# A change to a kernel

A Trainium2 kernel in raw Bass. Each change is traced through the code before it is run; then its result is given, and at the end why.

## The inputs

The reference program's inputs, by name, type and shape:

~~~text
L0_attn_x: float32 [8, 512, 256]
L0_attn_qw: float32 [256, 256]
L0_attn_qb: float32 [256]
L0_attn_kw: float32 [256, 256]
L0_attn_vw: float32 [256, 256]
L0_attn_vb: float32 [256]
L0_attn_ow: float32 [256, 256]
L0_attn_ob: float32 [256]
L0_attn_lna_w: float32 [256]
L0_attn_lnb_w: float32 [256]
L0_attn_lnc_w: float32 [16]
L0_attn_lnd_w: float32 [16]
L0_attn_lqw: float32 [16, 16]
L0_attn_lqb: float32 [16]
L0_attn_lkw: float32 [16, 16]
L0_attn_lkb: float32 [16]
L0_attn_lvw: float32 [16, 16]
L0_attn_lvb: float32 [16]
L0_ffn_router_weight: float32 [32, 256]
L0_ffn_router_bias: float32 [32]
L0_ffn_gate_w: float32 [32, 128, 256]
L0_ffn_up_w: float32 [32, 128, 256]
L0_ffn_down_w: float32 [32, 256, 128]
L0_ffn_shared_gate_w: float32 [256, 256]
L0_ffn_shared_up_w: float32 [256, 256]
L0_ffn_shared_down_w: float32 [256, 256]
~~~

## The kernel

This version passes the check below. Parts that the changes do not touch are left out, as marked.

~~~python
from contextlib import ExitStack
import numpy as np
import concourse.bass as bass
from concourse import mybir
F32 = mybir.dt.float32
BF16 = mybir.dt.bfloat16
I32 = mybir.dt.int32
U16 = mybir.dt.uint16
U32 = mybir.dt.uint32
ALU = mybir.AluOpType
ACT = mybir.ActivationFunctionType
AX = mybir.AxisListType
P = 128
BATCH, CTX, D = 8, 512, 256
HEADS, HD = 16, 16
ROWS = 16
TOKENS = BATCH * CTX
TT = TOKENS // P
REST = (CTX - ROWS) // ROWS
E, I, TOPK = 32, 128, 4
GROUPS, GSIZE, TOPG = 4, 8, 2
PAIRS = TOKENS * TOPK
KC = D // P
EPS = 1e-5
MASKED = -1e30
ITERATIONS = 3
DIFF_LIMIT, DIFF_FACTOR = 0.01, 0.1
ROUTE_SCALE = 2.5
SLOT_TILES = 160
assert (PAIRS + E * (P - 1)) // P <= SLOT_TILES
GROUPS_OF_TILES = [(1, 9), (9, 17), (17, 25), (25, 32)]
POOL_GROUP = 2
OUT_GROUPS = [(0, 1), (1, 9), (9, 17), (17, 25), (25, 29), (29, 32)]
LOADS = 8
CODE = 0x800
HOTS = 8
N_CONSTS = 27
STEPS = 14
WEIGHT_PARTS = 2 * TOPK + 2
EXPERTS_AT = [0, 1, 2, 3, 4, 7, 8, 9, 10, 11]
SHARED_AT = [5, 12]
FED_AT = sorted(EXPERTS_AT + SHARED_AT)
DONE_AT = sorted(EXPERTS_AT + [s + 1 for s in SHARED_AT])
NEXP, NFED = len(EXPERTS_AT), len(FED_AT)
BODIES = SLOT_TILES // NEXP
RING = 5
LAG = 3
EIDS = 12
assert BODIES * len(SHARED_AT) == TT and NEXP % RING == 0
ATT_STEPS = 4 + 6 * ITERATIONS - 1 + 3
LOGIT_STEPS = [4 + 6 * it + 2 for it in range(ITERATIONS)]
TILES_AT = [0, 0, 8, 8, 8, 7] + [0] * (ATT_STEPS - 6)
ROUTED_AT = 5
assert sum(TILES_AT) == TT - 1 and TILES_AT[ROUTED_AT]
ROOTS = [1, 1, GROUPS_OF_TILES[0], GROUPS_OF_TILES[1], HEADS, GROUPS_OF_TILES[2], GROUPS_OF_TILES[3],
         *[HEADS] * ITERATIONS, 1]
ROW_PARTS = [("lna", D), ("lnb", D), ("ob", D), ("lqb", HD), ("lkb", HD), ("lvb", HD), ("lnc", HD),
             ("lnd", HD), ("bias", E)]
ROW_AT = {}
for _name, _n in ROW_PARTS:
    ROW_AT[_name] = (sum(n for _, n in ROW_PARTS[:len(ROW_AT)]), _n)
ROW_LEN = sum(n for _, n in ROW_PARTS)
def counted(table, step):
    body, s = divmod(step, STEPS)
    return body * len(table) + sum(x < s for x in table)
def wait_count(eng, sem, body, per_body, offset):
    if isinstance(body, int):
        if body * per_body + offset > 0:
            eng.wait_ge(sem, body * per_body + offset)
    else:
        assert per_body + offset > 0
        eng.wait_ge(sem, body * per_body + offset)
def build_program(nc, x, qkvo, gate_up, down, sh_gate_up, sh_down, router, rows, cols, local, out,
                  tokens_dram, pairs_dram):
    ctx = ExitStack()
    with ctx:
        def sb(name, shape, dt=F32):
            return ctx.enter_context(nc.sbuf_tensor(name, shape, dt))
        def sem(name):
            return ctx.enter_context(nc.semaphore(name))
        bank = [ctx.enter_context(nc.psum_tensor(f"bank{i}", [P, 512], F32)) for i in range(8)]
        gu_w = sb("gu_w", [P, E, KC, 2 * I])
        dn_w = sb("dn_w", [P, E, D])
        sgu_w = sb("sgu_w", [P, 2, KC, 2 * I])
        sdn_w = sb("sdn_w", [P, 2, D])
        x_sb = sb("x_sb", [P, TT, D])
# ... lines 87 to 90 left out
        ident = sb("ident", [P, P])
# ... lines 92 to 102 left out
        def row(name):
            a, n = ROW_AT[name]
            return row_sb[:, a:a + n]
        scratch = sb("scratch", [P, 4 * TOPK * D])
        def piece(k, n=1):
            return scratch[:, k * TT * E:(k + n) * TT * E]
# ... lines 109 to 125 left out
        loopb = sb("loopb", [P, 22 * D])
        def lb(k, n=1):
            return loopb[:, k * D:(k + n) * D]
        xg = lb(0, RING).rearrange("p (r d) -> p r d", d=D)
        more = work[:, 1:3, :].rearrange("p a n -> p (a n)")
        yb = [lb(5 + k) for k in range(RING)] + [more[:, k * D:(k + 1) * D] for k in range(NEXP - RING)]
        xs = lb(10, 2).rearrange("p (r d) -> p r d", d=D)
        xT = lb(12, 2).rearrange("p (r c t) -> p r c t", r=2, c=KC)
        silu = lb(14).rearrange("p (r i) -> p r i", r=2)
        hid = lb(15).rearrange("p (r i) -> p r i", r=2)
        hidT = lb(16).rearrange("p (r i) -> p r i", r=2)
        hotr = lb(0, 4).bitcast(BF16).rearrange("p (b r h) -> p b r h", b=2, h=HOTS)
        hotj = lb(11, 5).bitcast(BF16).rearrange("p (b j h) -> p b j h", b=2, h=HOTS)
        top8 = dn_w[:, 18, :].rearrange("p (t j) -> p t j", j=8)
        idx8 = dn_w[:, 19, :].bitcast(U32).rearrange("p (t j) -> p t j", j=8)
        slots = lb(7, 4)
        slot_f = slots[:, 0:TT * TOPK].rearrange("p (t k) -> p t k", k=TOPK)
        slot_i = slots[:, P:4 * P].bitcast(I32).rearrange("p (m n) -> p m n", m=3)
# ... lines 144 to 199 left out
        tables_ready = sem("tables_ready")
        gathered = [sem(f"gathered{k}") for k in range(RING)]
        scattered = [sem(f"scattered{k}") for k in range(NEXP)]
        shared_in = [sem(f"shared_in{k}") for k in range(2)]
        staged = sem("staged")
        x_turned = sem("x_turned")
        xT_ready = sem("xT_ready")
        gu_done = sem("gu_done")
        silu_done = sem("silu_done")
        hid_ready = sem("hid_ready")
        hid_turned = sem("hid_turned")
        hidT_ready = sem("hidT_ready")
        y_done = sem("y_done")
        y_ready = sem("y_ready")
        pairs_in = [sem(f"pairs_in{s}") for s in range(LOADS)]
        added = sem("added")
        tile_summed = sem("tile_summed")
        stored = sem("stored")
        turn_ps = [bank[0][:, 0:D].rearrange("p (c t) -> p c t", c=KC),
                   bank[1][:, 0:D].rearrange("p (c t) -> p c t", c=KC)]
        logit_ps = [bank[2], bank[3]]
        att_ps = bank[4:8]
        x_rest = x[:, ROWS:CTX, :].rearrange("b (q j) d -> b q (j d)", j=REST)
        out_rest = out[:, ROWS:CTX, :].rearrange("b (q j) d -> b q (j d)", j=REST)
        tok_tiles = tokens_dram.rearrange("(p t) d -> p t d", t=TT)
# ... lines 225 to 228 left out
        def _(sp):
            sp.dma_start(x_sb[:, 0, :], x[:, 0:ROWS, :]).then_inc(att_x_in, 16)
            sp.dma_start(row_sb[:, :], rows.to_broadcast([P, ROW_LEN])).then_inc(small_in, 16)
            sp.dma_start(rt_w[:, :, :], router).then_inc(small_in, 16)
            for g, (a, b) in enumerate(GROUPS_OF_TILES):
                sp.dma_start(x_sb[:, a:b, :].rearrange("p j d -> p (j d)"),
                             x_rest[:, :, (a - 1) * D:(b - 1) * D]).then_inc(x_in[g], 16)
            for n, t in enumerate(tile_order):
                if n == TT - 1:
                    for m in range(4):
                        e = slice(8 * m, 8 * m + 8)
                        sp.dma_start(gu_w[:, e], gate_up[:, e]).then_inc(expert_w_in, 16)
                    sp.dma_start(sgu_w[:, :, :, :], sh_gate_up).then_inc(expert_w_in, 16)
                    sp.dma_start(sdn_w[:, :, :], sh_down).then_inc(expert_w_in, 16)
                sp.wait_ge(xn_ready, n + 1)
                sp.dma_start(tok_tiles[:, t, :], xn[:, n % 4, :]).then_inc(tok_stored[n % 4], 16)
            sp.wait_ge(hot_ready, 2)
            for m in range(4):
                e = slice(8 * m, 8 * m + 8)
                sp.dma_start(dn_w[:, e], down[:, e]).then_inc(expert_w_in, 16)
            for s in range(4):
                sp.wait_ge(tok_stored[s], 16 * (TT // 4))
            sp.wait_ge(tables_ready, 1)
            for w in range(2):
                sp.dma_start(xs[:, w, :], tok_tiles[:, w, :]).then_inc(shared_in[w], 16)
            with sp.Fori(1, BODIES) as body:
                for w in range(2):
                    sp.wait_ge(x_turned, (body - 1) * NFED + counted(FED_AT, SHARED_AT[w]) + 1)
                    sp.dma_start(xs[:, w, :], tok_tiles[:, bass.ds(body * 2 + w, 1), :].rearrange("p a d -> p (a d)")
                                 ).then_inc(shared_in[w], 16)
            for k in range(NEXP):
                sp.wait_ge(scattered[k], 16 * BODIES)
            for t in range(TT):
                if t >= LOADS:
                    sp.wait_ge(tile_summed, t - LOADS + 1)
                sp.dma_start(load4[:, t % LOADS].rearrange("p k d -> p (k d)"), pair_tiles[:, t, :]
                             ).then_inc(pairs_in[t % LOADS], 16)
        @block.gpsimd
        def _(pool):
            made = [0]
            def const(ins):
                made[0] += 1
                ins.then_inc(consts_made, 1)
                pool.wait_ge(consts_made, made[0])
# ... lines 273 to 277 left out
            def inverse_root(what):
                rstds[0] += 1
                pool.wait_ge(var_ready, rstds[0])
                if what == HEADS:
                    pool.tensor_tensor(hst[:, 3, :], hst[:, 2, :], half[:, 0:HEADS], ALU.pow).then_inc(rstd_ready, 1)
                else:
                    a, b = (0, 1) if what == 1 else what
                    pool.tensor_tensor(rstd[:, a:b], var_e[:, a:b], half[:, a:b], ALU.pow).then_inc(rstd_ready, 1)
# ... lines 286 to 327 left out
            pool.wait_ge(tables_ready, 1)
            def gather(k, index):
                pool.indirect_dma_start(out=xg[:, k, :], out_offset=None, in_=tokens_dram,
                                        in_offset=bass.IndirectOffsetOnAxis(ap=index, axis=0)
                                        ).then_inc(gathered[k], 16)
            for k in range(RING):
                gather(k, tok_at[:, k:k + 1])
            def wait_before_dma(sem_, body, per_body, offset):
                wait_count(pool, sem_, body, per_body, offset)
                if not isinstance(body, int):
                    pool.sem_inc(pool_seq, 1)
            def scatter(body, u):
                back, column = divmod(u, NEXP)
                wait_before_dma(y_ready, body, NFED, counted(DONE_AT, back * STEPS + EXPERTS_AT[column]) + 1)
                pool.indirect_dma_start(out=pairs_dram,
                                        out_offset=bass.IndirectOffsetOnAxis(ap=stage_s[:, column:column + 1], axis=0),
                                        in_=yb[column], in_offset=None, bounds_check=PAIRS - 1,
                                        oob_is_err=False).then_inc(scattered[column], 16)
            def body_of(body, first, last):
                for u, step in enumerate(EXPERTS_AT):
                    k = u % RING
                    if k == 0:
                        wait_before_dma(staged, body, 4, 2 + 2 * (u // RING))
                    if not (last and u >= NEXP - RING):
                        wait_before_dma(x_turned, body, NFED, counted(FED_AT, step) + 1)
                        gather(k, stage_g[:, u:u + 1])
                    if not (first and u < LAG):
                        scatter(body, u - LAG)
            body_of(0, True, False)
            with pool.Fori(1, BODIES - 1) as body:
                body_of(body, False, False)
            body_of(BODIES - 1, False, True)
            for u in range(NEXP - LAG, NEXP):
                scatter(BODIES - 1, u)
        @block.scalar
        def _(act):
            act.dma_start(w4[:, :, :, :], qkvo).then_inc(attw_in, 16)
            act.dma_start(col_sb[:, :], cols).then_inc(attw_in, 16)
            act.dma_start(local_sb[:, :, :], local).then_inc(attw_in, 16)
            def normalise(n, t):
                if n >= 4:
                    act.wait_ge(tok_stored[n % 4], 16 * (n // 4))
                    act.wait_ge(xn_turned, n - 3)
                act.activation(xn[:, n % 4, :], x_sb[:, t, :], ACT.Identity, bias=shift[:, t:t + 1],
                               scale=rstd[:, t:t + 1]).then_inc(xn_ready, 1)
            def keep_turned(n):
                act.wait_ge(xn_turned, n + 1)
                if n >= 2:
                    act.wait_ge(logits_done, n - 1)
                act.activation(xnT[:, n % 2], turn_ps[n % 2], ACT.Copy).then_inc(xnT_ready, 1)
            def scores(a, b):
                for h in range(2):
                    lo, hi = max(a, 16 * h), min(b, 16 * h + 16)
                    if lo < hi:
                        act.activation(sc3[:, lo:hi, :], logit_ps[h][:, (lo - 16 * h) * E:(hi - 16 * h) * E]
                                       .rearrange("p (t e) -> p t e", e=E), ACT.Sigmoid).then_inc(scores_done, 1)
            def load_table(function):
                act.activation(table_out[:, :], half[:, 0:1], function)
# ... lines 386 to 414 left out
            load_table(ACT.Sigmoid)
            act.wait_ge(norm_ready, len(GROUPS_OF_TILES) + 1)
            normalise(n, 0)
            keep_turned(n)
            act.wait_ge(logits_done, TT)
            scores(0, 1)
            load_table(ACT.Silu)
            def keep_x(body, step):
                f = counted(FED_AT, step)
                wait_count(act, x_turned, body, NFED, f + 1)
                prev = FED_AT[(f - 2) % NFED] + (1 if FED_AT[(f - 2) % NFED] in SHARED_AT else 0)
                wait_count(act, gu_done, body, STEPS, (f - 2) // NFED * STEPS + prev + 1)
                act.activation(xT[:, f % 2], turn_ps[f % 2], ACT.Copy).then_inc(xT_ready, 1)
            def gate(body, step):
                wait_count(act, gu_done, body, STEPS, step + 1)
                wait_count(act, hid_ready, body, STEPS, step - 1)
                act.activation(silu[:, step % 2], bank[2 + step % 2][:, 0:I], ACT.Silu).then_inc(silu_done, 1)
            def stage(body, h):
                for k in range(RING):
                    wait_count(act, gathered[k], body, 16 * 2, 16 * h if not isinstance(body, int) or body else 0)
                    wait_count(act, scattered[h * RING + k], body, 16, 0)
                at, first = h * RING, body * NEXP + h * RING
                act.activation(stage_g[:, at:at + RING], tok_at[:, bass.ds(first + RING, RING)], ACT.Copy).then_inc(staged, 1)
                act.activation(stage_s[:, at:at + RING], pair_at[:, bass.ds(first, RING)], ACT.Copy).then_inc(staged, 1)
            def body_of(body, last):
                for step in range(STEPS):
                    gate(body, step)
                    if (step + 2) % STEPS in FED_AT and not (last and step + 2 >= STEPS):
                        keep_x(body, step + 2)
                    if step + 2 == EXPERTS_AT[NEXP // 2 - 1] and not (isinstance(body, int) and body == 0):
                        stage(body, 1)
                    if step + 2 == EXPERTS_AT[NEXP - 1] and not last:
                        stage(body + 1, 0)
            act.wait_ge(tables_ready, 1)
# ... lines 449 to 452 left out
            body_of(0, False)
            with act.Fori(1, BODIES - 1) as body:
                body_of(body, False)
            body_of(BODIES - 1, True)
            for g, (a, b) in enumerate(OUT_GROUPS):
                act.wait_ge(tile_summed, b)
                if g == 0:
                    act.dma_start(out[:, 0:ROWS, :], x_sb[:, 0, :]).then_inc(stored, 16)
                else:
                    act.dma_start(out_rest[:, :, (a - 1) * D:(b - 1) * D],
                                  x_sb[:, a:b, :].rearrange("p j d -> p (j d)")).then_inc(stored, 16)
            act.wait_ge(stored, 16 * len(OUT_GROUPS))
        @block.tensor
        def _(pe):
            pe.wait_ge(consts_made, 3)
            pe.wait_ge(small_in, 32)
            def turn(n):
                pe.wait_ge(xn_ready, n + 1)
                if n >= 2:
                    pe.wait_ge(xnT_ready, n - 1)
                for c in range(KC):
                    ins = pe.transpose(turn_ps[n % 2][:, c, :], xn[:, n % 4, c * P:(c + 1) * P], ident[:, :])
                ins.then_inc(xn_turned, 1)
            def logits(n, t):
                pe.wait_ge(xnT_ready, n + 1)
                o = logit_ps[t // 16][:, (t % 16) * E:(t % 16 + 1) * E]
                for c in range(KC):
                    ins = pe.matmul(o, xnT[:, n % 2, c, :], rt_w[:, c, :], start=(c == 0), stop=(c == KC - 1),
                                    skip_group_check=True)
                ins.then_inc(logits_done, 1)
            step, turned = [0], [0]
            def after_dve():
                for _ in range(TILES_AT[step[0]]):
                    n = turned[0]
                    turn(n)
                    if n:
                        logits(n - 1, tile_order[n - 1])
                    turned[0] += 1
                if step[0] == ROUTED_AT:
                    logits(TT - 2, tile_order[TT - 2])
                step[0] += 1
                pe.wait_ge(att_ready, step[0])
# ... lines 495 to 555 left out
            after_dve()
            pe.matmul(att_ps[2][:, 0:1], ones_f[:, :], dsum[:, 0:1], start=True, stop=True).then_inc(att_pe, 1)
            after_dve()
            for c in range(KC):
# ... lines 560 to 577 left out
            turns = TT * TOPK // (2 * HOTS)
            def codes(i, first=False, last=False):
                for b in range(2):
                    pe.wait_ge(pairs_hot, i * 2 + b + 1)
                    for h in range(HOTS):
                        ins = pe.matmul(bank[0][:, 0:SLOT_TILES], hotr[:, b, :, h], hotj[:, b, :, h],
                                        start=(first and b == h == 0), stop=(last and b == 1 and h == HOTS - 1))
                    ins.then_inc(pairs_used, 1)
# ... lines 586 to 590 left out
            for c in range(2):
                ins = pe.matmul(bank[1][0:1, c * P:(c + 1) * P], ecol[:, c:c + 1], ident[:, :], start=True, stop=True)
            ins.then_inc(eid_turned, 1)
            pe.wait_ge(tables_ready, 1)
            pe.wait_ge(expert_w_in, 160)
            def turn_x(body, step):
                f = counted(FED_AT, step)
                s = step % STEPS
                if s in SHARED_AT:
                    w = SHARED_AT.index(s)
                    src = xs[:, w, :]
                    wait_count(pe, shared_in[w], body, 16, 16 * (step // STEPS + 1))
                else:
                    u = EXPERTS_AT.index(s) + step // STEPS * NEXP
                    src = xg[:, u % RING, :]
                    wait_count(pe, gathered[u % RING], body, 16 * NEXP // RING, 16 * (u // RING + 1))
                wait_count(pe, xT_ready, body, NFED, f - 1)
                for c in range(KC):
                    ins = pe.transpose(turn_ps[f % 2][:, c, :], src[:, c * P:(c + 1) * P], ident[:, :])
                ins.then_inc(x_turned, 1)
            def gate_up_of(body, step, eid):
                half_ = step in [s + 1 for s in SHARED_AT]
                f = counted(FED_AT, step - half_)
                if not half_:
                    wait_count(pe, xT_ready, body, NFED, f + 1)
                wait_count(pe, hid_ready, body, STEPS, step - 1)
                for c in range(KC):
                    if eid is None:
                        w = sgu_w[:, int(half_), c, :]
                    else:
                        w = gu_w[:, bass.ds(eid, 1), c, :].rearrange("p a i -> p (a i)")
                    ins = pe.matmul(bank[2 + step % 2][:, 0:2 * I], xT[:, f % 2, c, :], w, start=(c == 0),
                                    stop=(c == KC - 1))
                ins.then_inc(gu_done, 1)
            def turn_hid(body, step):
                wait_count(pe, hid_ready, body, STEPS, step + 1)
                wait_count(pe, hidT_ready, body, STEPS, step - 1)
                pe.transpose(bank[4 + step % 2][:, 0:P], hid[:, step % 2], ident[:, :]).then_inc(hid_turned, 1)
            def down_of(body, step, eid):
                s = step % STEPS
                first, second = s in SHARED_AT, s - 1 in SHARED_AT
                m = counted(DONE_AT, step)
                wait_count(pe, hidT_ready, body, STEPS, step + 1)
                if not second:
                    wait_count(pe, y_ready, body, NFED, m - 1)
                if eid is None:
                    w = sdn_w[:, int(second), :]
                else:
                    w = dn_w[:, bass.ds(eid, 1), :].rearrange("p a d -> p (a d)")
                ins = pe.matmul(bank[6 + m % 2][:, 0:D], hidT[:, step % 2], w, start=not second, stop=not first)
                ins.then_inc(y_done, 1)
            def body_of(body, first, last):
                src = (eids[0:1, body, 0:NEXP] if isinstance(body, int)
                       else eids[0:1, bass.ds(body, 1), 0:NEXP].rearrange("p a n -> p (a n)"))
                _, ids = nc.values_load_multi_w_load_instructions(
                    src, engines=(mybir.EngineType.PE,), min_val=0, max_val=E - 1,
                    skip_runtime_bounds_check_because="clamped to E - 1 where the table is made")
                eid_of = {s: ids[u] for u, s in enumerate(EXPERTS_AT)}
                for step in range(STEPS):
                    gate_up_of(body, step, eid_of.get(step))
                    if (step + 2) % STEPS in FED_AT and not (last and step + 2 >= STEPS):
                        turn_x(body, step + 2)
                    if not (first and step < 1):
                        turn_hid(body, step - 1)
                    if not (first and step < 2):
                        down_of(body, step - 2, eid_of.get(step - 2))
            turn_x(0, 0)
            turn_x(0, 1)
            body_of(0, True, False)
            with pe.Fori(1, BODIES - 1) as body:
                body_of(body, False, False)
            body_of(BODIES - 1, False, True)
            turn_hid(BODIES - 1, STEPS - 1)
            down_of(BODIES - 1, STEPS - 2, None)
            down_of(BODIES - 1, STEPS - 1, None)
        @block.vector
        def _(dve):
            done = [0]
            def seq(ins):
                done[0] += 1
                ins.then_inc(dve_seq, 1)
                dve.wait_ge(dve_seq, done[0])
            roots = [0]
            def root():
                roots[0] += 1
                dve.wait_ge(rstd_ready, roots[0])
            def ask_root(a, b):
                dve.tensor_scalar(var_e[:, a:b], mv[:, a:b, 1:2].rearrange("p t a -> p (t a)"), EPS, None, ALU.add
                                  ).then_inc(var_ready, 1)
            def shifts(a, b):
                root()
                dve.scalar_tensor_tensor(shift[:, a:b], mv[:, a:b, 0:1].rearrange("p t a -> p (t a)"), -1.0,
                                         rstd[:, a:b], ALU.mult, ALU.mult).then_inc(norm_ready, 1)
            def statistics(g):
                a, b = GROUPS_OF_TILES[g]
# ... lines 686 to 698 left out
            def route(a, b):
                n = b - a
                TG = n * GROUPS
                dve.wait_ge(scores_done, 3 if a == 0 else 2)
                sel_ab = sel[:, a * E:b * E]
                sel3 = sel_ab.rearrange("p (t e) -> p t e", e=E)
# ... lines 705 to 722 left out
                def groups(k):
                    return small[:, k, 0:TG].rearrange("p (t g) -> p t g", g=GROUPS)
# ... lines 725 to 759 left out
            others = route(1, TT)
            def fill(parts):
                for _ in range(parts):
                    next(others, None)
            pes, exps = [0], [0]
            def to_pe(ins):
                ins.then_inc(att_ready, 1)
            def from_pe():
                pes[0] += 1
                dve.wait_ge(att_pe, pes[0])
            def by_scalar():
                pes[0] += 1
            dve.wait_ge(att_x_in, 16)
            x0 = x_sb[:, 0, :]
            def centred(dst, src):
                seq(dve.bn_stats(stats[:, 0, :], src))
                seq(dve.bn_aggr(mv[:, 0, :], stats[:, 0, :]))
                ask_root(0, 1)
                root()
                seq(dve.tensor_scalar(dst, src, mv[:, 0, 0:1], rstd[:, 0:1], ALU.subtract, ALU.mult))
# ... lines 780 to 812 left out
            def heads(ap):
                return ap.rearrange("p (h d) -> p h d", d=HD)
            def per_head(ap):
                return ap.unsqueeze(2).to_broadcast([P, HEADS, HD])
            def per_dim(ap):
                return ap.unsqueeze(1).to_broadcast([P, HEADS, HD])
            def head_norm(dst, ps, bias, weight, fill_wait):
                seq(dve.tensor_tensor(heads(at_c), heads(ps), per_dim(row(bias)), ALU.add))
                seq(dve.tensor_tensor(at_d, at_c, at_c, ALU.mult))
                seq(dve.tensor_reduce(hst[:, 0, :], heads(at_d), AX.X, ALU.add))
                dve.tensor_scalar(hst[:, 2, :], hst[:, 0, :], 1.0 / HD, EPS, ALU.mult, ALU.add).then_inc(var_ready, 1)
                fill_wait()
                root()
                seq(dve.tensor_tensor(heads(at_c), heads(at_c), per_head(hst[:, 3, :]), ALU.mult))
                return dve.tensor_tensor(heads(dst), heads(at_c), per_dim(row(weight)), ALU.mult)
# ... lines 828 to 843 left out
            def per_row(ap):
                return ap.unsqueeze(2).to_broadcast([P, HEADS, 32])
# ... lines 846 to 937 left out
            codes_b = code_u[:, :].bitcast(BF16)
            def hot_pairs(i, first=False):
                for b in range(2):
                    if not first:
                        dve.wait_ge(pairs_used, i * 2 + b - 1)
                    g = (slice(b * HOTS, b * HOTS + HOTS) if first else bass.ds(i * (2 * HOTS) + b * HOTS, HOTS))
                    def by(column, n):
                        return column.unsqueeze(1).to_broadcast([P, n, HOTS])
                    dve.tensor_tensor(hotr[:, b], iota_b[:, 0:P, :], by(slot_b[:, 0, g], P), ALU.is_equal
                                      ).then_inc(rows_hot, 1)
                    dve.tensor_tensor(hotj[:, b], iota_b[:, :, :], by(slot_b[:, 1, g], SLOT_TILES), ALU.is_equal)
                    dve.wait_ge(rows_hot, i * 2 + b + 1)
                    dve.tensor_tensor(hotr[:, b], hotr[:, b], by(codes_b[:, g], P), ALU.mult).then_inc(pairs_hot, 1)
            hot_pairs(0, first=True)
            with dve.Fori(1, TT * TOPK // (2 * HOTS)) as i:
# ... lines 953 to 964 left out
            hot_score = cnt.rearrange("p (t e) -> p t e", e=E)
            def weights(part):
                k, reduce = divmod(part, 2)
                if k < TOPK and not reduce:
# ... lines 969 to 971 left out
                elif not reduce:
                    seq(dve.tensor_reduce(sum4, wts[:, :, :], AX.X, ALU.add))
                    seq(dve.tensor_scalar(sum4, sum4, 1e-20, None, ALU.add))
                else:
                    seq(dve.reciprocal(sum4, sum4))
                    seq(dve.tensor_scalar(sum4, sum4, ROUTE_SCALE, None, ALU.mult))
                    seq(dve.tensor_tensor(wts[:, :, :], wts[:, :, :],
                                          sum4.unsqueeze(2).to_broadcast([P, TT, TOPK]), ALU.mult))
            def hidden(body, step):
                wait_count(dve, silu_done, body, STEPS, step + 1)
                wait_count(dve, hid_turned, body, STEPS, step - 1)
                dve.tensor_tensor(hid[:, step % 2], silu[:, step % 2], bank[2 + step % 2][:, I:2 * I], ALU.mult
                                  ).then_inc(hid_ready, 1)
            def keep_hid(body, step):
                wait_count(dve, hid_turned, body, STEPS, step + 1)
                wait_count(dve, y_done, body, STEPS, step - 1)
                dve.tensor_copy(hidT[:, step % 2], bank[4 + step % 2][:, 0:P]).then_inc(hidT_ready, 1)
            def keep_y(body, step):
                s = step % STEPS
                if s in SHARED_AT:
                    return
                m = counted(DONE_AT, step)
                wait_count(dve, y_done, body, STEPS, step + 1)
                ps = bank[6 + m % 2][:, 0:D]
                if s - 1 in SHARED_AT:
                    w = SHARED_AT.index(s - 1) + 2 * (step // STEPS)
                    if isinstance(body, int):
                        xt = x_sb[:, 2 * body + w, :]
                    else:
                        xt = x_sb[:, bass.ds(body * 2 + w, 1), :].rearrange("p a d -> p (a d)")
                    dve.tensor_tensor(xt, ps, xt, ALU.add).then_inc(y_ready, 1)
                else:
                    u = EXPERTS_AT.index(s)
                    wait_count(dve, scattered[u], body, 16, 16 * (step // STEPS))
                    dve.tensor_copy(yb[u], ps).then_inc(y_ready, 1)
            def body_of(body, first):
                for step in range(STEPS):
                    hidden(body, step)
                    if not (first and step < 1):
                        keep_hid(body, step - 1)
                    if not (first and step < 2):
                        keep_y(body, step - 2)
                    if first and 1 <= step <= WEIGHT_PARTS:
                        weights(step - 1)
# ... lines 1016 to 1019 left out
            keep_y(BODIES - 1, STEPS - 2)
            keep_y(BODIES - 1, STEPS - 1)
            for t in range(0, TT, 2):
                for k in range(TOPK):
                    for tile in (t, t + 1):
                        if k == 0:
                            dve.wait_ge(pairs_in[tile % LOADS], 16 * (tile // LOADS + 1))
                        else:
                            dve.wait_ge(added, t * (TOPK - 1) + (k - 1) * 2 + tile - t + 1)
                        ins = dve.scalar_tensor_tensor(x_sb[:, tile, :], load4[:, tile % LOADS, k, :],
                                                       wts[:, tile, k:k + 1], x_sb[:, tile, :], ALU.mult, ALU.add)
                        ins.then_inc(added if k < TOPK - 1 else tile_summed, 1)
def kernel(**inputs):
    import concourse.bacc as bacc
    from concourse.bass_utils import run_bass_kernel_spmd
    a = {n.replace("L0_attn_", "").replace("L0_ffn_", ""): np.asarray(v) for n, v in inputs.items()}
    def chunked(w):
        w = w.reshape(*w.shape[:-2], -1, P, w.shape[-1])
        return np.ascontiguousarray(np.moveaxis(w, -2, 0))
# ... lines 1039 to 1042 left out
    arrays = {
# ... lines 1044 to 1052 left out
        "in_local": np.ascontiguousarray(
            np.stack([np.tile(a[n].T, (P // HD, 1)) for n in ("lqw", "lkw", "lvw")], axis=1)),
    }
    nc = bacc.Bacc("TRN2", target_bir_lowering=False, num_devices=1)
    args = [nc.dram_tensor(n, v.shape, mybir.dt.from_np(v.dtype), kind="ExternalInput").ap()
            for n, v in arrays.items()]
    out = nc.dram_tensor("out", (BATCH, CTX, D), F32, kind="ExternalOutput").ap()
    tokens_dram = nc.dram_tensor("tokens_dram", (TOKENS, D), F32).ap()
    pairs_dram = nc.dram_tensor("pairs_dram", (PAIRS, D), F32).ap()
# ... lines 1062 to 1065 left out
~~~

## The check

Each version is built for the chip and then run in the instruction-level simulator with its race detector on. The run must end, and the outputs must be finite and agree with the reference within bounds. A version can fail by a data race, a semaphore race, a deadlock, NaN or inf, wrong values, a read of memory that it has not written, or a refusal by the build. The simulator fills memory that was never written with NaN and refuses most reads of bytes that still belong to an earlier tile.

## Change 1, to the kernel above

~~~diff
--- before.py
+++ after.py
@@ -35,18 +35,17 @@
 CODE = 0x800
 HOTS = 8
 N_CONSTS = 27
-STEPS = 14
+STEPS = 12
 WEIGHT_PARTS = 2 * TOPK + 2
-EXPERTS_AT = [0, 1, 2, 3, 4, 7, 8, 9, 10, 11]
-SHARED_AT = [5, 12]
-FED_AT = sorted(EXPERTS_AT + SHARED_AT)
-DONE_AT = sorted(EXPERTS_AT + [s + 1 for s in SHARED_AT])
-NEXP, NFED = len(EXPERTS_AT), len(FED_AT)
+SHARED_AT = [10, 11]
+EXPERTS_AT = [s for s in range(STEPS) if s not in SHARED_AT]
+NEXP = len(EXPERTS_AT)
 BODIES = SLOT_TILES // NEXP
+LATE = TT - BODIES
 RING = 5
 LAG = 3
 EIDS = 12
-assert BODIES * len(SHARED_AT) == TT and NEXP % RING == 0
+assert LATE % 2 == 0 and NEXP == 2 * RING
 ATT_STEPS = 4 + 6 * ITERATIONS - 1 + 3
 LOGIT_STEPS = [4 + 6 * it + 2 for it in range(ITERATIONS)]
 TILES_AT = [0, 0, 8, 8, 8, 7] + [0] * (ATT_STEPS - 6)
@@ -60,16 +59,27 @@
 for _name, _n in ROW_PARTS:
     ROW_AT[_name] = (sum(n for _, n in ROW_PARTS[:len(ROW_AT)]), _n)
 ROW_LEN = sum(n for _, n in ROW_PARTS)
-def counted(table, step):
-    body, s = divmod(step, STEPS)
-    return body * len(table) + sum(x < s for x in table)
-def wait_count(eng, sem, body, per_body, offset):
+def wait_count(eng, sem, body, per_body, offset, loop_from=1):
     if isinstance(body, int):
         if body * per_body + offset > 0:
             eng.wait_ge(sem, body * per_body + offset)
     else:
-        assert per_body + offset > 0
+        assert loop_from * per_body + offset > 0
         eng.wait_ge(sem, body * per_body + offset)
+def late_loop(eng, parts, first):
+    def turn_of(turn, skip=()):
+        for i in range(2):
+            for part, offset in parts:
+                if (i, offset) not in skip:
+                    part(turn, i + offset)
+    pairs = [(i, offset) for i in range(2) for _, offset in parts]
+    first()
+    turn_of(0, [(i, o) for i, o in pairs if i + o < 0])
+    turn_of(1)
+    with eng.Fori(2, LATE // 2 - 1) as turn:
+        turn_of(turn)
+    turn_of(LATE // 2 - 1, [(i, o) for i, o in pairs if i + o > 1])
+    turn_of(LATE // 2, [(i, o) for i, o in pairs if i + o >= 0])
 def build_program(nc, x, qkvo, gate_up, down, sh_gate_up, sh_down, router, rows, cols, local, out,
                   tokens_dram, pairs_dram):
     ctx = ExitStack()
@@ -134,6 +144,12 @@
         silu = lb(14).rearrange("p (r i) -> p r i", r=2)
         hid = lb(15).rearrange("p (r i) -> p r i", r=2)
         hidT = lb(16).rearrange("p (r i) -> p r i", r=2)
+        late_x = scratch[:, 0:LATE * D].rearrange("p (t d) -> p t d", t=LATE)
+        late_silu = lb(0, 2).rearrange("p (r n) -> p r n", r=2)
+        late_up = lb(2, 2).rearrange("p (r n) -> p r n", r=2)
+        late_h = lb(17, 2).rearrange("p (r n) -> p r n", r=2)
+        late_hidT = lb(19, 2).rearrange("p (r m t) -> p r m t", r=2, m=2)
+        late_out = [lb(4), lb(21)]
         hotr = lb(0, 4).bitcast(BF16).rearrange("p (b r h) -> p b r h", b=2, h=HOTS)
         hotj = lb(11, 5).bitcast(BF16).rearrange("p (b j h) -> p b j h", b=2, h=HOTS)
         top8 = dn_w[:, 18, :].rearrange("p (t j) -> p t j", j=8)
@@ -200,7 +216,7 @@
         tables_ready = sem("tables_ready")
         gathered = [sem(f"gathered{k}") for k in range(RING)]
         scattered = [sem(f"scattered{k}") for k in range(NEXP)]
-        shared_in = [sem(f"shared_in{k}") for k in range(2)]
+        shared_in = sem("shared_in")
         staged = sem("staged")
         x_turned = sem("x_turned")
         xT_ready = sem("xT_ready")
@@ -211,6 +227,19 @@
         hidT_ready = sem("hidT_ready")
         y_done = sem("y_done")
         y_ready = sem("y_ready")
+        weights_made = sem("weights_made")
+        late_in = sem("late_in")
+        late_ready = sem("late_ready")
+        late_turned = sem("late_turned")
+        late_xT = sem("late_xT")
+        late_gu = sem("late_gu")
+        late_gated = sem("late_gated")
+        late_hid = sem("late_hid")
+        late_hturned = sem("late_hturned")
+        late_hT = sem("late_hT")
+        late_down = sem("late_down")
+        late_y = sem("late_y")
+        late_added = sem("late_added")
         pairs_in = [sem(f"pairs_in{s}") for s in range(LOADS)]
         added = sem("added")
         tile_summed = sem("tile_summed")
@@ -249,13 +278,14 @@
             for s in range(4):
                 sp.wait_ge(tok_stored[s], 16 * (TT // 4))
             sp.wait_ge(tables_ready, 1)
-            for w in range(2):
-                sp.dma_start(xs[:, w, :], tok_tiles[:, w, :]).then_inc(shared_in[w], 16)
+            sp.dma_start(xs[:, 0, :], tok_tiles[:, 0, :]).then_inc(shared_in, 16)
+            sp.wait_ge(weights_made, 1)
+            sp.dma_start(late_x[:, :, :].rearrange("p t d -> p (t d)"),
+                         tok_tiles[:, TT - LATE:TT, :].rearrange("p t d -> p (t d)")).then_inc(late_in, 16)
             with sp.Fori(1, BODIES) as body:
-                for w in range(2):
-                    sp.wait_ge(x_turned, (body - 1) * NFED + counted(FED_AT, SHARED_AT[w]) + 1)
-                    sp.dma_start(xs[:, w, :], tok_tiles[:, bass.ds(body * 2 + w, 1), :].rearrange("p a d -> p (a d)")
-                                 ).then_inc(shared_in[w], 16)
+                sp.wait_ge(x_turned, body * STEPS)
+                sp.dma_start(xs[:, 0, :], tok_tiles[:, bass.ds(body, 1), :].rearrange("p a d -> p (a d)")
+                             ).then_inc(shared_in, 16)
             for k in range(NEXP):
                 sp.wait_ge(scattered[k], 16 * BODIES)
             for t in range(TT):
@@ -338,7 +368,7 @@
                     pool.sem_inc(pool_seq, 1)
             def scatter(body, u):
                 back, column = divmod(u, NEXP)
-                wait_before_dma(y_ready, body, NFED, counted(DONE_AT, back * STEPS + EXPERTS_AT[column]) + 1)
+                wait_before_dma(y_ready, body, STEPS, back * STEPS + EXPERTS_AT[column] + 1)
                 pool.indirect_dma_start(out=pairs_dram,
                                         out_offset=bass.IndirectOffsetOnAxis(ap=stage_s[:, column:column + 1], axis=0),
                                         in_=yb[column], in_offset=None, bounds_check=PAIRS - 1,
@@ -349,7 +379,7 @@
                     if k == 0:
                         wait_before_dma(staged, body, 4, 2 + 2 * (u // RING))
                     if not (last and u >= NEXP - RING):
-                        wait_before_dma(x_turned, body, NFED, counted(FED_AT, step) + 1)
+                        wait_before_dma(x_turned, body, STEPS, step + 1)
                         gather(k, stage_g[:, u:u + 1])
                     if not (first and u < LAG):
                         scatter(body, u - LAG)
@@ -359,6 +389,27 @@
             body_of(BODIES - 1, False, True)
             for u in range(NEXP - LAG, NEXP):
                 scatter(BODIES - 1, u)
+            def late_input(turn, i):
+                wait_count(pool, late_turned, turn, 2, i - 1, 2)
+                src = late_x[:, 2 * turn + i, :] if isinstance(turn, int) else (
+                    late_x[:, bass.ds(turn * 2 + i, 1), :].rearrange("p a d -> p (a d)"))
+                pool.tensor_copy(xs[:, i % 2, :], src).then_inc(late_ready, 1)
+            def late_gating(turn, i):
+                wait_count(pool, late_gated, turn, 2, i + 1, 2)
+                wait_count(pool, late_hturned, turn, 2, i - 1, 2)
+                pool.tensor_tensor(late_h[:, i % 2], late_silu[:, i % 2], late_up[:, i % 2], ALU.mult
+                                   ).then_inc(late_hid, 1)
+            def late_add(turn, i):
+                wait_count(pool, late_y, turn, 2, i + 1, 2)
+                if isinstance(turn, int):
+                    xt = x_sb[:, TT - LATE + 2 * turn + i, :]
+                else:
+                    xt = x_sb[:, bass.ds(turn * 2 + (TT - LATE + i), 1), :].rearrange("p a d -> p (a d)")
+                pool.tensor_tensor(xt, xt, late_out[i % 2], ALU.add).then_inc(late_added, 1)
+            pool.wait_ge(late_in, 16)
+            pool.wait_ge(x_turned, BODIES * STEPS)
+            late_loop(pool, [(late_gating, 0), (late_add, -2), (late_input, 2)], first=lambda: (
+                late_input(0, 0), late_input(0, 1)))
         @block.scalar
         def _(act):
             act.dma_start(w4[:, :, :, :], qkvo).then_inc(attw_in, 16)
@@ -420,11 +471,9 @@
             scores(0, 1)
             load_table(ACT.Silu)
             def keep_x(body, step):
-                f = counted(FED_AT, step)
-                wait_count(act, x_turned, body, NFED, f + 1)
-                prev = FED_AT[(f - 2) % NFED] + (1 if FED_AT[(f - 2) % NFED] in SHARED_AT else 0)
-                wait_count(act, gu_done, body, STEPS, (f - 2) // NFED * STEPS + prev + 1)
-                act.activation(xT[:, f % 2], turn_ps[f % 2], ACT.Copy).then_inc(xT_ready, 1)
+                wait_count(act, x_turned, body, STEPS, step + 1)
+                wait_count(act, gu_done, body, STEPS, step - 1)
+                act.activation(xT[:, step % 2], turn_ps[step % 2], ACT.Copy).then_inc(xT_ready, 1)
             def gate(body, step):
                 wait_count(act, gu_done, body, STEPS, step + 1)
                 wait_count(act, hid_ready, body, STEPS, step - 1)
@@ -439,7 +488,7 @@
             def body_of(body, last):
                 for step in range(STEPS):
                     gate(body, step)
-                    if (step + 2) % STEPS in FED_AT and not (last and step + 2 >= STEPS):
+                    if not (last and step + 2 >= STEPS):
                         keep_x(body, step + 2)
                     if step + 2 == EXPERTS_AT[NEXP // 2 - 1] and not (isinstance(body, int) and body == 0):
                         stage(body, 1)
@@ -454,6 +503,29 @@
             with act.Fori(1, BODIES - 1) as body:
                 body_of(body, False)
             body_of(BODIES - 1, True)
+            def late_keep_x(turn, i):
+                wait_count(act, late_turned, turn, 2, i + 1, 2)
+                wait_count(act, late_gu, turn, 2, i - 1, 2)
+                act.activation(xT[:, i % 2], turn_ps[i % 2], ACT.Copy).then_inc(late_xT, 1)
+            def late_gate(turn, i):
+                wait_count(act, late_gu, turn, 2, i + 1, 2)
+                wait_count(act, late_hid, turn, 2, i - 1, 2)
+                gu = bank[2 + i % 2][:, :].rearrange("p (m k i) -> p m k i", m=2, k=2)
+                act.activation(late_silu[:, i % 2].rearrange("p (m i) -> p m i", m=2), gu[:, :, 0, :], ACT.Silu)
+                act.activation(late_up[:, i % 2].rearrange("p (m i) -> p m i", m=2), gu[:, :, 1, :], ACT.Copy
+                               ).then_inc(late_gated, 1)
+            def late_keep_hid(turn, i):
+                wait_count(act, late_hturned, turn, 2, i + 1, 2)
+                wait_count(act, late_down, turn, 2, i - 1, 2)
+                act.activation(late_hidT[:, i % 2].rearrange("p m t -> p (m t)"), bank[4 + i % 2][:, 0:2 * P], ACT.Copy
+                               ).then_inc(late_hT, 1)
+            def late_keep_y(turn, i):
+                wait_count(act, late_down, turn, 2, i + 1, 2)
+                wait_count(act, late_added, turn, 2, i - 1, 2)
+                act.activation(late_out[i % 2], bank[6 + i % 2][:, 0:D], ACT.Copy).then_inc(late_y, 1)
+            act.wait_ge(gu_done, BODIES * STEPS)
+            late_loop(act, [(late_gate, 0), (late_keep_x, 1), (late_keep_hid, -1), (late_keep_y, -2)],
+                      first=lambda: late_keep_x(0, 0))
             for g, (a, b) in enumerate(OUT_GROUPS):
                 act.wait_ge(tile_summed, b)
                 if g == 0:
@@ -594,32 +666,27 @@
             pe.wait_ge(tables_ready, 1)
             pe.wait_ge(expert_w_in, 160)
             def turn_x(body, step):
-                f = counted(FED_AT, step)
                 s = step % STEPS
                 if s in SHARED_AT:
-                    w = SHARED_AT.index(s)
-                    src = xs[:, w, :]
-                    wait_count(pe, shared_in[w], body, 16, 16 * (step // STEPS + 1))
+                    src = xs[:, 0, :]
+                    wait_count(pe, shared_in, body, 16, 16 * (step // STEPS + 1))
                 else:
                     u = EXPERTS_AT.index(s) + step // STEPS * NEXP
                     src = xg[:, u % RING, :]
                     wait_count(pe, gathered[u % RING], body, 16 * NEXP // RING, 16 * (u // RING + 1))
-                wait_count(pe, xT_ready, body, NFED, f - 1)
+                wait_count(pe, xT_ready, body, STEPS, step - 1)
                 for c in range(KC):
-                    ins = pe.transpose(turn_ps[f % 2][:, c, :], src[:, c * P:(c + 1) * P], ident[:, :])
+                    ins = pe.transpose(turn_ps[step % 2][:, c, :], src[:, c * P:(c + 1) * P], ident[:, :])
                 ins.then_inc(x_turned, 1)
             def gate_up_of(body, step, eid):
-                half_ = step in [s + 1 for s in SHARED_AT]
-                f = counted(FED_AT, step - half_)
-                if not half_:
-                    wait_count(pe, xT_ready, body, NFED, f + 1)
+                wait_count(pe, xT_ready, body, STEPS, step + 1)
                 wait_count(pe, hid_ready, body, STEPS, step - 1)
                 for c in range(KC):
                     if eid is None:
-                        w = sgu_w[:, int(half_), c, :]
+                        w = sgu_w[:, SHARED_AT.index(step), c, :]
                     else:
                         w = gu_w[:, bass.ds(eid, 1), c, :].rearrange("p a i -> p (a i)")
-                    ins = pe.matmul(bank[2 + step % 2][:, 0:2 * I], xT[:, f % 2, c, :], w, start=(c == 0),
+                    ins = pe.matmul(bank[2 + step % 2][:, 0:2 * I], xT[:, step % 2, c, :], w, start=(c == 0),
                                     stop=(c == KC - 1))
                 ins.then_inc(gu_done, 1)
             def turn_hid(body, step):
@@ -627,18 +694,13 @@
                 wait_count(pe, hidT_ready, body, STEPS, step - 1)
                 pe.transpose(bank[4 + step % 2][:, 0:P], hid[:, step % 2], ident[:, :]).then_inc(hid_turned, 1)
             def down_of(body, step, eid):
-                s = step % STEPS
-                first, second = s in SHARED_AT, s - 1 in SHARED_AT
-                m = counted(DONE_AT, step)
                 wait_count(pe, hidT_ready, body, STEPS, step + 1)
-                if not second:
-                    wait_count(pe, y_ready, body, NFED, m - 1)
+                wait_count(pe, y_ready, body, STEPS, step - 1)
                 if eid is None:
-                    w = sdn_w[:, int(second), :]
+                    w = sdn_w[:, SHARED_AT.index(step % STEPS), :]
                 else:
                     w = dn_w[:, bass.ds(eid, 1), :].rearrange("p a d -> p (a d)")
-                ins = pe.matmul(bank[6 + m % 2][:, 0:D], hidT[:, step % 2], w, start=not second, stop=not first)
-                ins.then_inc(y_done, 1)
+                pe.matmul(bank[6 + step % 2][:, 0:D], hidT[:, step % 2], w, start=True, stop=True).then_inc(y_done, 1)
             def body_of(body, first, last):
                 src = (eids[0:1, body, 0:NEXP] if isinstance(body, int)
                        else eids[0:1, bass.ds(body, 1), 0:NEXP].rearrange("p a n -> p (a n)"))
@@ -648,7 +710,7 @@
                 eid_of = {s: ids[u] for u, s in enumerate(EXPERTS_AT)}
                 for step in range(STEPS):
                     gate_up_of(body, step, eid_of.get(step))
-                    if (step + 2) % STEPS in FED_AT and not (last and step + 2 >= STEPS):
+                    if not (last and step + 2 >= STEPS):
                         turn_x(body, step + 2)
                     if not (first and step < 1):
                         turn_hid(body, step - 1)
@@ -663,6 +725,40 @@
             turn_hid(BODIES - 1, STEPS - 1)
             down_of(BODIES - 1, STEPS - 2, None)
             down_of(BODIES - 1, STEPS - 1, None)
+            def late_turn(turn, i):
+                wait_count(pe, late_ready, turn, 2, i + 1, 2)
+                wait_count(pe, late_xT, turn, 2, i - 1, 2)
+                for c in range(KC):
+                    ins = pe.transpose(turn_ps[i % 2][:, c, :], xs[:, i % 2, c * P:(c + 1) * P], ident[:, :])
+                ins.then_inc(late_turned, 1)
+            def late_gate_up(turn, i):
+                wait_count(pe, late_xT, turn, 2, i + 1, 2)
+                wait_count(pe, late_gated, turn, 2, i - 1, 2)
+                for m in range(2):
+                    for c in range(KC):
+                        ins = pe.matmul(bank[2 + i % 2][:, m * 2 * I:(m + 1) * 2 * I], xT[:, i % 2, c, :],
+                                        sgu_w[:, m, c, :], start=(c == 0), stop=(c == KC - 1))
+                ins.then_inc(late_gu, 1)
+            def late_turn_hid(turn, i):
+                wait_count(pe, late_hid, turn, 2, i + 1, 2)
+                wait_count(pe, late_hT, turn, 2, i - 1, 2)
+                for m in range(2):
+                    ins = pe.transpose(bank[4 + i % 2][:, m * P:(m + 1) * P], late_h[:, i % 2, m * P:(m + 1) * P],
+                                       ident[:, :])
+                ins.then_inc(late_hturned, 1)
+            def late_down_of(turn, i):
+                wait_count(pe, late_hT, turn, 2, i + 1, 2)
+                wait_count(pe, late_y, turn, 2, i - 1, 2)
+                for m in range(2):
+                    ins = pe.matmul(bank[6 + i % 2][:, 0:D], late_hidT[:, i % 2, m, :], sdn_w[:, m, :],
+                                    start=(m == 0), stop=(m == 1))
+                ins.then_inc(late_down, 1)
+            pe.wait_ge(xT_ready, BODIES * STEPS)
+            pe.wait_ge(hid_ready, BODIES * STEPS)
+            pe.wait_ge(hidT_ready, BODIES * STEPS)
+            pe.wait_ge(y_ready, BODIES * STEPS)
+            late_loop(pe, [(late_gate_up, 0), (late_turn, 1), (late_turn_hid, -1), (late_down_of, -2)],
+                      first=lambda: late_turn(0, 0))
         @block.vector
         def _(dve):
             done = [0]
@@ -977,6 +1073,7 @@
                     seq(dve.tensor_scalar(sum4, sum4, ROUTE_SCALE, None, ALU.mult))
                     seq(dve.tensor_tensor(wts[:, :, :], wts[:, :, :],
                                           sum4.unsqueeze(2).to_broadcast([P, TT, TOPK]), ALU.mult))
+                    dve.sem_inc(weights_made, 1)
             def hidden(body, step):
                 wait_count(dve, silu_done, body, STEPS, step + 1)
                 wait_count(dve, hid_turned, body, STEPS, step - 1)
@@ -988,17 +1085,13 @@
                 dve.tensor_copy(hidT[:, step % 2], bank[4 + step % 2][:, 0:P]).then_inc(hidT_ready, 1)
             def keep_y(body, step):
                 s = step % STEPS
+                wait_count(dve, y_done, body, STEPS, step + 1)
+                ps = bank[6 + step % 2][:, 0:D]
                 if s in SHARED_AT:
-                    return
-                m = counted(DONE_AT, step)
-                wait_count(dve, y_done, body, STEPS, step + 1)
-                ps = bank[6 + m % 2][:, 0:D]
-                if s - 1 in SHARED_AT:
-                    w = SHARED_AT.index(s - 1) + 2 * (step // STEPS)
                     if isinstance(body, int):
-                        xt = x_sb[:, 2 * body + w, :]
+                        xt = x_sb[:, body + step // STEPS, :]
                     else:
-                        xt = x_sb[:, bass.ds(body * 2 + w, 1), :].rearrange("p a d -> p (a d)")
+                        xt = x_sb[:, bass.ds(body + step // STEPS, 1), :].rearrange("p a d -> p (a d)")
                     dve.tensor_tensor(xt, ps, xt, ALU.add).then_inc(y_ready, 1)
                 else:
                     u = EXPERTS_AT.index(s)
@@ -1024,6 +1117,8 @@
                     for tile in (t, t + 1):
                         if k == 0:
                             dve.wait_ge(pairs_in[tile % LOADS], 16 * (tile // LOADS + 1))
+                            if tile >= TT - LATE:
+                                dve.wait_ge(late_added, tile - (TT - LATE) + 1)
                         else:
                             dve.wait_ge(added, t * (TOPK - 1) + (k - 1) * 2 + tile - t + 1)
                         ins = dve.scalar_tensor_tensor(x_sb[:, tile, :], load4[:, tile % LOADS, k, :],
~~~

### Trace

1. The diff, hunk by hunk.
- Constants: STEPS 12, SHARED_AT [10, 11], EXPERTS_AT 0..9, NEXP 10, BODIES 16, LATE 16; `counted` goes, `wait_count` gains `loop_from`, `late_loop` is new.
- Buffers: `late_x` over `scratch`, `late_silu`, `late_up`, `late_h`, `late_hidT` and `late_out` over `lb` 0..4 and 17..21.
- Semaphores: one `shared_in`, `weights_made`, twelve late ones.
- SP: one shared tile per body into `xs[:, 0]`; a bulk load of `late_x`.
- Pool: counts by STEPS; `late_input`, `late_gating`, `late_add`.
- ACT: `keep_x` by step; four late parts.
- PE: `turn_x`, `gate_up_of`, `down_of` by step, every down matmul with start and stop; four late parts on banks 0..7.
- DVE: `weights_made` increment; `keep_y` adds steps 10 and 11 separately into `x_sb`; a `late_added` wait.

2. Sizes. `late_x` takes 16*256 = 4096 columns, exactly `4 * TOPK * D`. The last `lb` index is 21 of 22, so nothing leaves `loopb`. Late gate/up uses two 256-column halves, 512 fp32, one full bank. The tenants of `lb` 17..21 and `load4` are in omitted lines and are not judged.

3. `late_loop` by hand. Pool: `first` inputs items 0 and 1. Turn 0 gates 0, inputs 2, gates 1, inputs 3; both adds are skipped. Turn 1 gates 2, adds 0, inputs 4, and so on. `Fori(2, 7)` runs turns 2..6, inputting up to 15. Turn 7 skips inputs and adds 12, 13; turn 8 adds only 14, 15. For offset 1, `first` does 0, turn 7 ends at 15. For offset -1, turn 8 does only item 15. Each item occurs once. The smallest loop wait is 2*2 - 2 - 1 = 1, so the assertion holds.

4. Can the late engines lock? PE trip n does gate_up(n), turn(n+1), turn_hid(n-1), down(n-2). turn(n+1) needs input(n+1), issued in Pool trip n-1. turn_hid(n-1) needs gating(n-1), also trip n-1. down(n-2) needs keep_hid(n-2), ACT trip n-1. ACT trip n needs PE trip n, and Pool trip n needs ACT trip n. Every arrow goes to the same trip in the order PE, ACT, Pool, or back a trip. No cycle appears.

5. Reuse of late buffers. `late_gate(i)` waits `late_hid` at i-1, so gating(i-2) has read its slot. `late_gating` waits `late_hturned` i-1; `late_keep_hid` waits `late_down` i-1; `late_keep_y` waits `late_added` i-1. Banks 2/3 wait `late_gated`, 4/5 wait `late_hT`, 6/7 wait `late_y`, 0/1 wait `late_xT`. The second gate/up group's start clears the bank's written bits but not data, as the Trainium skill's PSUM page states, and the first group is already complete. The sums survive.

6. Entry to the late phase. ACT waits `gu_done` 192 before overwriting `xT` and the old `xg` bytes. PE waits `xT_ready`, `hid_ready`, `hidT_ready` and `y_ready`, all 192, before the banks. All 12 steps of 16 bodies increment each, so 192 is reached. Pool waits `x_turned` 192 before `xs`. Pool operands are all SBUF, which is legal.

7. SP and `xs[:, 0]`. Body 0's tile is loaded before the `weights_made` wait, so DVE can reach part 9 at step 10. The load for body b waits `x_turned` 12b, after both transposes of body b-1; PE waits `shared_in` 16(b+1) at steps 10 and 11. One DMA is in flight on that semaphore at a time. The order holds. The `weights_made` increment follows a `seq` wait; which scratch pieces are read is partly omitted.

8. Pool gather and scatter. For body 1, gather u=0 waits `x_turned` 13 and scatter(-3) is column 7, waiting `y_ready` 12 - 12 + 7 + 1 = 8. `stage(body + 1, 0)` at step 7 waits scatters 0..4, issued by u=7, whose `x_turned` wait of 8 was met at PE step 5. This neither locks nor outruns.

9. Now `keep_y`. Step 10 of body b executes `dve.tensor_tensor(xt, ps, xt, ALU.add)` on `x_sb[:, b, :]`, bank 6. Step 11 executes the same on the same `x_sb[:, b, :]`, bank 7. Previously `start=not second, stop=not first` joined both halves in PSUM and `x_sb` was updated once per tile. Now the second add reads what the first writes, on DVE. Does any wait stand between them?

10. In the tail the lines are `keep_y(BODIES - 1, STEPS - 2)` then `keep_y(BODIES - 1, STEPS - 1)`. The first waits `y_done` 191, adds into tile 15 and raises `y_ready` to 191. The second waits `y_done` 192. That comes from `down_of(15, 11)`, which waits `hidT_ready` 192 and `y_ready` 15*12 + 11 - 1 = 190. Count 190 is reached by step 9's copy, not by step 10's add. Thus `y_done` 192 can stand before the first add has finished, or even begun. No DVE instruction lies between the adds.

11. Is the middle of the run closed some other way? For body b, add 10 is issued at trip 0 of b+1, then hidden(1), keep_hid(0), add 11. hidden(1) depends on `hid_ready` counts up to 12(b+1); keep_hid(0) on `hid_turned` 12(b+1)+1, whose source is hidden(0), issued before add 10. The first wait on add 10's own count is PE's `down_of` of step 12, needing `y_ready` 12b+11, and its `y_done` count is 12b+13; add 11 waits only 12b+12. Not closed by semaphores there either.

12. Does DVE queue order close it? The Trainium skill's VectorE page says that the drain does not make a same-engine read after write safe: it asks for a semaphore or an intervening DVE op. The tail pair has neither. The kernel follows that discipline elsewhere: `seq` waits after each dependent op, `rows_hot` is awaited even with the `hotj` op between, and `added` is awaited between two adds of one tile. The equal forward sweep may keep the actual numbers right, so the symptom is an unordered access, not wrong values.

13. The final sum. Tiles 16..31 wait `late_added` tile-15, matching Pool's adds; tiles 0..15 were touched by DVE only. Tile 15 is read much later, after waits on loads that wait `tile_summed` from later DVE ops. This one holds.

14. Weighing. The late pipeline, its counts and its banks close on printed waits. The fault found is the unordered read after write of `x_sb[:, b, :]` between steps 10 and 11, present in every body and barest in the tail. The forecast is a data race reported on `x_sb`; the remaining doubt is whether the detector orders consecutive DVE instructions by itself, and the omitted aliases.

Verdict before the run: it fails with a data race (chance of passing: 27 in 100).

### Result

The version failed with a data race.

~~~text
RaceCondition: Single-core race (core 0)
READ(x_sb) without proper synchronization with prior op WRITE(x_sb) which is DVE instruction #426, but this READ is only synchronized with DVE instructions through #425.
Prior Instruction I-3926 : DVE TensorTensor out=[dt.float32@x_sb_set:R[DVE_tmp_3933][[8192, 128], [1, 256]]] in=[dt.float32@bank6_set:[[512, 128], [1, 256]], dt.float32@x_sb_set:R[DVE_tmp_3933][[8192, 128], [1, 256]]] op=AluOpType.add  update:S[y_ready]++1
Current Instruction I-3944 : DVE TensorTensor wait:S[y_done]>=R[DVE_tmp_3911] out=[dt.float32@x_sb_set:R[DVE_tmp_3933][[8192, 128], [1, 256]]] in=[dt.float32@bank7_set:[[512, 128], [1, 256]], dt.float32@x_sb_set:R[DVE_tmp_3933][[8192, 128], [1, 256]]] op=AluOpType.add  update:S[y_ready]++1
~~~

## Trying a fix

Step 9 of the trace found this fault. I-3926 is step 10's add from `bank6_set`, DVE #426; I-3944 is step 11's from `bank7_set`. Its `y_done` wait reaches only #425, which fits `keep_hid(body, -1)`. Step 11 must await the first add's own `y_ready` count.

~~~diff
--- before.py
+++ after.py
@@ -1089,4 +1089,6 @@
                 ps = bank[6 + step % 2][:, 0:D]
                 if s in SHARED_AT:
+                    if s == SHARED_AT[1]:
+                        wait_count(dve, y_ready, body, STEPS, step)
                     if isinstance(body, int):
                         xt = x_sb[:, body + step // STEPS, :]
~~~

The add of step 10 raises `y_ready` to body * 12 + 11. In the next body step is -1, so the wait asks for 12 * body - 1, the same count; in the tail it asks for 191. The increment comes from an add already issued, so the wait cannot lock, and the loop assertion sees 11. The remaining risk is a fault in the late phase that this race hid, above all an alias of `scratch` or `loopb` in left-out lines. Chance of passing: 86 in 100.

The patched version passed the check.

The run confirms that the wait closes the reported race and that no second fault stood behind it under this check; the patched version was not run on a chip. It cures the fault: the second add now follows the completion of the add whose sum it reads. It gives up only the freedom to start that add earlier. The forecast's doubt about aliases rested on left-out lines, and the run met no such fault.

## Why change 1 failed

A wait orders a read only after what its count requires, and DVE program order alone does not order a read after a write. The first half follows from the counts, the second from the message, and the VectorE page of the Trainium skill agrees. The original kernel needed no such wait: it joined both halves in PSUM with `start=not second, stop=not first` and added once per tile.

Chip harm is unclear. The page says that one intervening DVE op removes the measured hazard, and the loop pair has `hidden` and `keep_hid` between. The tail pair has none, but a full-tile read after a full-tile write is not among the cases that the page lists as measured.

The trace in hindsight. The trace's forecast was right. Steps 10 and 11 decided it: 190 against 191 in the tail, and 12b+12 against 12b+13 in the loop, both recount correctly.

One side remark is false. Step 13 says "tiles 0..15 were touched by DVE only", but SP loads `x_sb` and ACT's `normalise` reads it; what holds is that from the expert phase to the end of the final sum only DVE writes those tiles. The step's conclusion does not need that sentence.

The result settles step 14's doubt: the detector does not order DVE instructions by program order, even with two others between. Steps 2 and 7 left aliases and scratch pieces in omitted lines open. The patched version, which differs only by the printed wait, passed with them.

To carry over. When one accumulated PSUM result is split into two read-modify-write adds by one engine on the same SBUF tile, check that an explicit drain stands between them or that the second add waits, directly or through other engines, for a count that cannot be reached before the first add has completed; a wait on the matmul feeding it may not ensure that.
